# A change to a kernel

A Trainium2 kernel in Tile. Each change is traced through the code before it is run; then its result is given, and at the end why.

## The inputs

The reference program's inputs, by name, type and shape:

~~~text
x: float32 [32, 128, 512]
ctx_2048: float32 [32, 128, 512]
L0_attn_Wq: float32 [512, 512]
L0_attn_Wk: float32 [512, 512]
L0_attn_Wv: float32 [512, 512]
L0_attn_Wo: float32 [512, 512]
L0_xattn_gamma: float32 []
L0_ffn_w1: float32 [2048, 512]
L0_ffn_b1: float32 [2048]
L0_ffn_ln_g: float32 [2048]
L0_ffn_ln_b: float32 [2048]
L0_ffn_w2: float32 [512, 2048]
L0_ffn_b2: float32 [512]
~~~

## The kernel

This version passes the check below. Parts that the changes do not touch are left out, as marked.

~~~python
from contextlib import ExitStack
import heapq
import numpy as np
import concourse.bass as bass
import concourse.tile as tile
from concourse import mybir
from concourse.masks import make_identity
from concourse._compat import with_exitstack
F32 = mybir.dt.float32
F32R = mybir.dt.float32r
BF16 = mybir.dt.bfloat16
FP8 = mybir.dt.float8e4
# ... lines 13 to 16 left out
AX = mybir.AxisListType
PSUM = bass.MemoryType.PSUM
DRAM = bass.MemoryType.DRAM
P = 128
NB = 32
S = 128
D = 512
NH = 16
HD = D // NH
XH = 8
XD = S // XH
DI = 2048
NC = D // P
NI = DI // P
# ... lines 31 to 40 stand in the diff
    c = np.zeros((P, NCONST), np.float32)
    inv = (1.0 / np.float32(10000.0) ** (np.arange(0, HD, 2, dtype=np.float32) / np.float32(HD))).astype(np.float32)
    ang = np.outer(np.arange(S, dtype=np.float32), inv).astype(np.float32).astype(np.float64)
    c[:, COSQ:COSQ + 16] = np.cos(ang) / np.sqrt(HD)
    c[:, SINQ:SINQ + 16] = np.sin(ang) / np.sqrt(HD)
    c[:, COSK:COSK + 16] = np.cos(ang)
    c[:, SINK:SINK + 16] = np.sin(ang)
    return c
# ... lines 49 to 55 stand in the diff
        self.left, self.free_at = 0, 0.0
        self.readers, self.writers = [], []
class Op:
    __slots__ = ("kind", "engine", "cost", "fn", "deps", "bufs", "new", "at", "rel", "prio", "end", "lat")
class Plan:
    LAG = 0.2
    SAME = {"DVE": 0.13, "Pool": 0.1}
    slack = 0.1
# ... lines 64 to 68 left out
    def buf(self, tag, name=None):
        n, hist, count, pool, shape, dtype, ring = self.tags[tag]
        self.tags[tag][2] += 1
        name = name or f"{tag}_{count}"
        def make(k):
            if ring:
                return ring[k % n]
            return pool.tile(list(shape), dtype, tag=tag, name=name, bufs=n)
        return Buf(tag, make)
    def op(self, kind, cost, fn, ins=(), outs=(), prio=0.0, lat=None, rel=0.0, join=False):
        o = Op()
        o.kind, o.engine, o.cost, o.fn, o.end = kind, kind.split(".")[0], cost, fn, None
        o.at, o.prio = prio, prio + self.off.get(kind, self.off.get("Pool" + kind[kind.index("."):], 0.0))
        o.rel = rel
        o.lat = self.LAG if lat is None else lat
        o.deps, o.new = [], []
        o.bufs = list(dict.fromkeys(list(ins) + list(outs)))
        for b in ins:
            o.deps += b.writers
        for b in outs:
            if not b.writers:
                o.new.append(b)
            if not join:
                o.deps += b.writers + b.readers
        o.deps = list(dict.fromkeys(o.deps))
        for b in ins:
            b.readers.append(o)
        for b in outs:
            b.writers.append(o)
        for b in o.bufs:
            b.left += 1
        self.kinds.setdefault(kind, []).append(o)
# ... lines 101 to 103 left out
                if o.at >= at - 1e-6:
                    o.at -= by
                    o.prio -= by
    def start(self, o):
        t = max(self.free.get(o.engine, 0.0), o.rel)
        for d in o.deps:
# ... lines 110 to 121 stand in the diff
        self.free = {}
        first = len(self.nc.cur_bb.bb.instructions)
        heads = {k: 0 for k in self.kinds}
        while heads:
            best = None
            for k, i in heads.items():
                o = self.kinds[k][i]
                t = self.start(o)
                if t is not None:
                    key = (int(t / self.slack), o.prio)
# ... lines 132 to 134 left out
            _, t, o = best
            for b in o.new:
                hist = self.tags[b.tag][1]
                b.t = b.make(len(hist))
                hist.append(b)
            o.fn()
            o.end = t + o.cost
            self.free[o.engine] = o.end
            for b in o.bufs:
                b.left -= 1
                b.free_at = max(b.free_at, o.end + (o.lat if o.lat > self.LAG else 0.0))
            heads[o.kind] += 1
            if heads[o.kind] == len(self.kinds[o.kind]):
                del heads[o.kind]
                if o.kind in then:
                    then[o.kind]()
        prev = {}
        for i in list(self.nc.cur_bb.bb.instructions)[first:]:
# ... lines 153 to 159 left out
def decoder_kernel(ctx: ExitStack, tc: tile.TileContext, x, xT, cx, cxT, wqkT, wvT, woT, gamma,
                   w1T, b1, ln_g, ln_b, w2T, b2, cst, out):
    nc = tc.nc
    def pool(stack, name, bufs=1, **kw):
        return stack.enter_context(tc.tile_pool(name=name, bufs=bufs, **kw))
    const = pool(ctx, "const")
# ... lines 166 to 173 stand in the diff
    nc.gpsimd.memset(none, -1.0)
    gam = const.tile([P, 1], F32, tag="gam", name="gam")
    w1q = const.tile([P, NC, DI], FP8, tag="w1q", name="w1q")
    w2q = const.tile([P, NI, D], FP8, tag="w2q", name="w2q")
# ... lines 178 to 186 stand in the diff
        small = pool(st1, "sma")
        ps = pool(st1, "psa", 2, space=PSUM)
        st2 = ExitStack()
        wqkv = pool(st2, "wqkv", side="right")
        pl = Plan(nc, tc, OFF1)
        NB1 = C1['nb']
        cs = wts.tile([P, NCONST], F32, tag="cs", name="cs")
# ... lines 194 to 203 stand in the diff
                                pattern=[[-1, S]], channel_multiplier=1)
        vring = [wts.tile([P, NC * XH, 2 * XD], F32, tag=f"v1{i}", name=f"v1{i}") for i in range(2)]
        for t in vring:
# ... lines 207 to 213 stand in the diff
                ("oh", 2, (P, NC, S), F32R), ("ol", 2, (P, NC, S), F32R), ("ya", 2, (P, D), F32),
                ("x1", 2, (P, D), F32)):
            pl.tag(name, n, pa, shape, dtype)
        pl.tag("v1", 2, ring=vring)
        pl.tag("w", 4, ring=(None,) * 4)
        for name, shape in (("nm", (P, 4)), ("den", (P, 4)), ("rd", (P, 4)), ("st", (P, 6)), ("mv", (P, 2)),
                            ("rsa", (P, 1)), ("rs", (P, 1)), ("nm1", (P, 1)), ("wtot", (P, 1)), ("wsc", (P, 1))):
            pl.tag(name, 4, small, shape)
        for name, n in (("mm", C1['mm']), ("tr", C1['tr']), ("sc", C1['sc']), ("po", C1['po'])):
            pl.tag(name, n, ps, (P, D))
        pl.tag("part", 2, wts, (P, 16))
        def dma(kind, fn, kb, ins=(), outs=(), prio=0.0, rel=0.0):
            pl.op("SP." + kind, max(0.55, kb / 340), fn, ins, outs, prio, 2.2 + kb / 340, rel)
        def split_weight(name, wts, src, cols):
            hi = wts.tile([P, NC, cols], F32R, tag=f"{name}h", name=f"{name}h")
            lo = wts.tile([P, NC, cols], F32R, tag=f"{name}l", name=f"{name}l")
            halves = []
            for j in range(cols // 512):
                sl = slice(j * 512, (j + 1) * 512)
                w = pl.buf("w")
                halves.append(w)
                def part(c, sl=sl, w=w):
                    t = pl.buf("wst")
                    dma("w", lambda: nc.sync.dma_start(t.t, src[:, c, sl]), 262, (), (t,), -1.0)
# ... lines 238 to 241 left out
                    pl.op("DVE.wl", 0.6, lambda: nc.vector.tensor_tensor(
                        lo[:, c, sl], t.t, hi[:, c, sl].bitcast(F32), ALU.subtract), (t,), (w,), -1.0)
                for c in range(NC):
                    part(c)
            return hi, lo, halves
        def en(e):
            return nc.vector if e == "DVE" else nc.gpsimd
        def cp(e):
            return nc.scalar.copy if e == "ACT" else nc.vector.tensor_copy
        XS, ROT, PV, QK, PT, OH, X1 = {}, {}, {}, {}, {}, {}, {}
        def load(b):
            at = b
            XS[b] = xt, xs = pl.buf("xt"), pl.buf("xs")
            dma("x", lambda: nc.sync.dma_start(xt.t, xT[b]), 262, (), (xt,), at, (b - 1.5) * 17.8)
            dma("x", lambda: nc.sync.dma_start(xs.t, x[b]), 262, (), (xs,), at, (b - 0.5) * 17.8)
        def project(kind, pq, parts, w, sl, wb, prio):
            steps = [(a, t, c) for a, t in ((0, 0), (1, 0), (0, 1)) for c in range(NC)]
            m = C1['pc']
            for i in range(0, 12, m):
                def mm(i=i):
                    for k in range(i, i + m):
                        a, t, c = steps[k]
# ... lines 264 to 287 stand in the diff
            pl.op(e + ".ct", 0.4 if e == "DVE" else 1.9, lambda: en(e).tensor_scalar(
                v1.t[:, :, 0:XD], t2.t, 1.0, None, ALU.mult), (t2,), (v1,), at)
            dma("cv", lambda: nc.sync.dma_start(c_d[b], v1.t), 512, (v1,), (), at)
        def stage_q(b):
            at = b
            xt, xs = XS[b]
            xh, xl = pl.buf("xh"), pl.buf("xl")
            e = C1['xhe']
            pl.op(e + ".xh", 0.52 if e == "ACT" else 0.34, lambda: cp(e)(xh.t, xt.t), (xt,), (xh,), at)
            pl.op("Pool.xl", 1.225, lambda: nc.gpsimd.tensor_tensor(xl.t, xt.t, xh.t.bitcast(F32), ALU.subtract),
                  (xt, xh), (xl,), at)
            ROT[b] = []
            for side, (co, so) in enumerate(((COSQ, SINQ), (COSK, SINK))):
                rope(b, side, co, so, xh, xl, at + 0.2 * side)
            pv, v = pl.buf("mm"), pl.buf("v")
            project("qkv", pv, (xh, xl), wv, slice(0, D), wv[2][0], at + 0.4)
            pl.op("ACT.v", 0.48, lambda: nc.scalar.copy(v.t, pv.t), (pv,), (v,), at + 0.4)
            PV[b] = v
        def rope(b, side, co, so, xh, xl, at):
            pq, ra, rb = pl.buf("mm"), pl.buf("ra"), pl.buf("rb")
            project("qkv", pq, (xh, xl), wqk, slice(side * D, (side + 1) * D), wqk[2][side], at)
            cos = cs[:, co:co + 16].unsqueeze(1).to_broadcast([P, 2 * NH, 16])
            sin = cs[:, so:so + 16].unsqueeze(1).to_broadcast([P, NH, 16])
            def products():
                v4 = pq.t.rearrange("p (h t f) -> p h t f", t=2, f=16)
                nc.vector.tensor_tensor(ra.t.rearrange("p h t f -> p (h t) f"),
                                        pq.t.rearrange("p (g f) -> p g f", f=16), cos, ALU.mult)
                nc.vector.tensor_tensor(rb.t[:, :, 0, :], v4[:, :, 1, :], sin, ALU.mult)
                nc.vector.tensor_tensor(rb.t[:, :, 1, :], v4[:, :, 0, :], sin, ALU.mult)
            pl.op("DVE.rope", 1.3, products, (pq,), (ra, rb), at)
            def sums():
                nc.gpsimd.tensor_tensor(ra.t[:, :, 0, :], ra.t[:, :, 0, :], rb.t[:, :, 0, :], ALU.subtract)
                nc.gpsimd.tensor_tensor(ra.t[:, :, 1, :], ra.t[:, :, 1, :], rb.t[:, :, 1, :], ALU.add)
            pl.op("Pool.rope", 1.38, sums, (ra, rb), (ra,), at)
            ROT[b].append(ra)
        def stage_s(b):
            at = b
            qk = []
            for side in range(2):
                def turn(side=side):
                    pt, t, ra = pl.buf("tr"), pl.buf("qkT"), ROT[b][side]
                    def tr():
                        r = ra.t.rearrange("p h t f -> p (h t f)")
                        for c in range(NC):
                            nc.tensor.transpose(pt.t[:, c * P:(c + 1) * P], r[:, c * P:(c + 1) * P], ident)
                    pl.op("PE.qkT", 0.44, tr, (ra,), (pt,), at)
                    e = C1['qke']
                    pl.op(e + ".qkT", 0.48 if e == "ACT" else 0.6, lambda: cp(e)(
                        t.t.rearrange("p a b -> p (a b)"), pt.t), (pt,), (t,), at)
                    qk.append(t)
                turn()
            qT, kT = qk
            PT[b] = []
            def head(h):
                p = at + 0.2 + 0.15 * h
                r = slice(32 * h, 32 * h + 32)
                sc, nm, pr, den, rd = pl.buf("sc"), pl.buf("nm"), pl.buf("pr"), pl.buf("den"), pl.buf("rd")
                def scores():
                    for c in range(NC):
                        nc.tensor.matmul(sc.t[:, c * P:(c + 1) * P], qT.t[r, c, :], kT.t[r, c, :],
                                         start=True, stop=True)
                pl.op("PE.sc", 0.875, scores, (qT, kT), (sc,), p)
                pl.op("DVE.mask", 0.6, lambda: nc.vector.tensor_tensor(
                    pr.t, sc.t.rearrange("p (a b) -> p a b", b=S), cmask.unsqueeze(1).to_broadcast([P, 4, S]), ALU.add),
                    (sc,), (pr,), p)
                pl.op("DVE.nm", 0.6, lambda: nc.vector.tensor_reduce(nm.t, pr.t, AX.X, ALU.max, negate=True),
                      (pr,), (nm,), p)
                def exps():
                    for c in range(NC):
                        nc.scalar.activation(pr.t[:, c, :], pr.t[:, c, :], AF.Exp, bias=nm.t[:, c:c + 1],
                                             accum_out=den.t[:, c:c + 1])
                pl.op("ACT.exp", 1.55, exps, (pr, nm), (pr, den), p)
                pl.op("DVE.rd", 0.1, lambda: nc.vector.reciprocal(rd.t, den.t), (den,), (rd,), p)
                e = C1['pre'][h]
                pl.op(e + ".pr", 0.6 if e == "DVE" else 1.01, lambda: en(e).tensor_tensor(
                    pr.t, pr.t, rd.t.unsqueeze(2).to_broadcast([P, 4, S]), ALU.mult), (pr, rd), (pr,), p)
                p2 = p
                pt, t = pl.buf("tr"), pl.buf("prT")
                def turn():
                    for c in range(NC):
                        nc.tensor.transpose(pt.t[:, c * P:(c + 1) * P], pr.t[:, c, :], ident)
                pl.op("PE.prT", 0.44, turn, (pr,), (pt,), p2)
                e2 = C1['prTe'][h]
                pl.op(e2 + ".prT", 0.48 if e2 == "ACT" else 0.6, lambda: cp(e2)(
                    t.t.rearrange("p a b -> p (a b)"), pt.t), (pt,), (t,), p2)
# ... lines 373 to 375 left out
        def stage_o(b):
            at = b
            po, oh, ol, v = pl.buf("po"), pl.buf("oh"), pl.buf("ol"), PV[b]
            xs = XS[b][1]
            pt = PT[b]
            def weigh():
                for c in range(NC):
                    for h in range(4):
                        n = 4 * c + h
                        nc.tensor.matmul(po.t[32 * h:32 * h + 32, c * P:(c + 1) * P], v.t[:, n * HD:(n + 1) * HD],
                                         pt[h].t[:, c, :], start=True, stop=True)
            pl.op("PE.pv", 1.2, weigh, pt + [v], (po,), at)
            pl.op("ACT.oh", 0.48, lambda: nc.scalar.copy(oh.t.rearrange("p a b -> p (a b)"), po.t), (po,), (oh,), at)
            pl.op("DVE.ol", 0.6, lambda: nc.vector.tensor_tensor(
                ol.t.rearrange("p a b -> p (a b)"), po.t, oh.t.bitcast(F32).rearrange("p a b -> p (a b)"),
                ALU.subtract), (po, oh), (ol,), at)
            py, y, x1 = pl.buf("mm"), pl.buf("ya"), pl.buf("x1")
            project("wo", py, (oh, ol), wo, slice(0, D), wo[2][0], at)
            pl.op("DVE.y", 0.6, lambda: nc.vector.tensor_tensor(y.t, py.t, xs.t, ALU.add), (py, xs), (y,), at)
            st, mv, ra, rs, nm = pl.buf("st"), pl.buf("mv"), pl.buf("rsa"), pl.buf("rs"), pl.buf("nm1")
# ... lines 396 to 399 left out
            def scale():
                nc.gpsimd.tensor_scalar(nm.t, mv.t[:, 0:1], -1.0, None, ALU.mult)
                nc.gpsimd.tensor_scalar(ra.t, mv.t[:, 1:2], 1.0, EPS, ALU.mult, ALU.add)
                nc.gpsimd.tensor_tensor(rs.t, ra.t, nhalf, ALU.pow)
            pl.op("Pool.y", 0.9, scale, (mv,), (nm, ra, rs), at)
            e = C1['lne']
# ... lines 406 to 412 stand in the diff
            def size(j):
                at = (0.5 * k + 0.2 * j / n) * C1['wl']
                t = pl.buf("wst")
                dma("wq", lambda: nc.sync.dma_start(t.t, src[:, j * 512:(j + 1) * 512]), 262, (), (t,), at, (C1["wq"] + at) * 17.8)
                pl.op("ACT.wq", 0.62, lambda: nc.scalar.activation(t.t, t.t, AF.Abs, accum_out=part.t[:, j:j + 1]),
                      (t,), (t, part), at)
            for j in range(n):
                size(j)
            at = (0.5 * k + 0.2) * C1['wl']
            pl.op("DVE.wq", 0.1, lambda: nc.vector.tensor_reduce(tot.t, part.t, AX.X, ALU.add), (part,), (tot,), at)
            pl.op("PE.wq", 0.22, lambda: nc.tensor.matmul(pt.t[:, 0:1], ones, tot.t, start=True, stop=True),
                  (tot,), (pt,), at)
            def scale():
                nc.vector.tensor_scalar(wmean[:, k:k + 1], pt.t[:, 0:1], 1.0 / (D * DI), 1e-5, ALU.mult, ALU.max)
                nc.vector.reciprocal(sc.t, wmean[:, k:k + 1])
                nc.vector.tensor_scalar(wback[:, k:k + 1], wmean[:, k:k + 1], 1e-5, None, ALU.mult)
            pl.op("DVE.wq", 0.33, scale, (pt,), (sc,), at)
            def quant(j):
                at = (0.5 * k + 0.2 + 0.3 * j / n) * C1['wl']
                t = pl.buf("wst")
                dma("wq", lambda: nc.sync.dma_start(t.t, src[:, j * 512:(j + 1) * 512]), 262, (), (t,), at, (C1["wq"] + at) * 17.8)
                pl.op("Pool.wq", 0.76, lambda: nc.gpsimd.tensor_scalar(t.t, t.t, sc.t, MAGIC, ALU.mult, ALU.add),
                      (t, sc), (t,), at)
                def step():
                    nc.vector.tensor_scalar(t.t, t.t, MAGIC, 1.0, ALU.subtract, ALU.min)
                    nc.vector.tensor_scalar(dst[:, j * 512:(j + 1) * 512], t.t, -1.0, None, ALU.max, saturate=False)
                pl.op("DVE.wq", 0.7, step, (t,), (t,), at)
# ... lines 440 to 442 left out
        wqk = split_weight("wqk", wqkv, wqkT, 2 * D)
        wv = split_weight("wv", wqkv, wvT, D)
        wo = split_weight("wo", wts, woT, D)
# ... lines 446 to 452 left out
            stage_s(b)
            stage_o(b)
        pl.slack = C1['slack']
        NQ = CFG['NQ']
        kring, qring = [], []
        def early():
# ... lines 459 to 472 stand in the diff
    pb = pool(ctx, "pb", 2)
    cb = pool(ctx, "cb")
    ps = pool(ctx, "psb", 2, space=PSUM)
    b1_b = cb.tile([P, DI], F32, tag="b1_b", name="b1_b")
    g_b = cb.tile([P, DI], F32, tag="g_b", name="g_b")
    bb_b = cb.tile([P, DI], F32, tag="bb_b", name="bb_b")
    b2_b = cb.tile([P, D], F32, tag="b2_b", name="b2_b")
    magic = cb.tile([P, 1], F32, tag="magic", name="magic")
    nc.gpsimd.memset(magic, MAGIC)
    pl = Plan(nc, tc, OFF2)
    NB2 = CFG['nb']
    NQ = CFG['NQ']
    for name, n, shape, dtype in (
            ("cT", CFG["cT"], (P, NC * XH, 2 * XD), F32),
            ("ex", CFG['ex'], (P, 2, D), F32), ("f", CFG["f"], (P, D), F32), ("num", CFG["num"], (P, D), F32), ("x1", CFG["x1"], (P, D), F32),
            ("rden", CFG["rden"], (P, D), F32), ("x2", CFG["x2"], (P, D), F32), ("x2b", CFG["xb"], (P, D), F32), ("q1", CFG["q1"], (P, D), FP16),
            ("q1T", 2, (P, NC, P), FP16), ("z", CFG["z"], (P, DI), F32), ("q2", 2, (P, DI), FP16),
            ("q2T", CFG["q2T"], (P, NI, P), FP16), ("t1", 1, (P, D), F32)):
        pl.tag(name, n, pb, shape, dtype)
    pl.tag("kp", NQ, ring=kring)
# ... lines 493 to 499 stand in the diff
        pl.tag(name, 4 if shape[1] > 8 else 8, sm2, shape, dtype)
    for name, n, shape in (("mx", CFG["mx"], (P, CFG["mxw"], D)), ("sT", CFG["sT"], (P, CFG["stw"], D)), ("acc", CFG['acc'], (P, D)), ("m", CFG['m'], (P, D))):
        if n:
            pl.tag(name, n, ps, shape)
    pl.tag("F", 3, dram, (XH, 2 * XD, D))
    pl.tag("rd", 3, dram, (XH, D))
    def dma(kind, fn, kb, ins=(), outs=(), prio=0.0, rel=0.0):
        pl.op("SP." + kind, max(0.55, kb / 340), fn, ins, outs, prio, 2.2 + kb / 340, rel)
    consts = []
    for i, (t, src, kb) in enumerate([
            (b1_b, b1, 1048), (b2_b, b2, 262), (g_b, ln_g, 1048), (bb_b, ln_b, 1048)]):
        pl.tag(f"const{i}", 1, ring=(t,))
# ... lines 512 to 590 stand in the diff
        return CFG['last_' + key] if last(b) else CFG[key]
    def bank(b, use):
        t = eng(b, 'bank_' + use)
        v = pl.buf(t)
        return v
    def flat(v):
        t = v.t
        return t if len(t.shape) == 2 else t.rearrange("p a b -> p (a b)")
    def width(b, use):
        t = eng(b, "bank_" + use)
        return CFG[{"mx": "mxw", "sT": "stw"}[t]] if t != "m" else 1
    def cp(e):
        return nc.scalar.copy if e == "ACT" else nc.vector.tensor_copy
    F, SS = {}, {}
    def b2_(b, g):
        at = b + 0.5 * g
        k, q, v, acc, f = K[b, g], Q[b, g], V[b], pl.buf("acc"), pl.buf("f")
# ... lines 608 to 635 stand in the diff
        at += 0.5
        e = CFG['acce']
        pl.op(e + ".acc", 0.5 if e == "ACT" else 0.6, lambda: cp(e)(f.t, acc.t), (acc,), (f,), at)
        if g == 0:
            F[b] = pl.buf("F")
        fd = F[b]
        dma("f", lambda: nc.sync.dma_start(fd.t[4 * g:4 * g + 4].rearrange("h t c -> (h t) c"), f.t), 262,
            (f,), (fd,), at)
    def scaled(e, p, o, v, sl, sc, sh, prio, ins, outs, mv=None):
        w = sl.stop - sl.start
        if e == "ACT":
            nb = pl.buf("nb")
            if mv is None:
                pl.op("Pool." + p, 0.26, lambda: nc.gpsimd.tensor_tensor(nb.t, sh.t, sc.t, ALU.mult), (sh, sc), (nb,), prio)
            else:
                pl.op("Pool." + p, 0.3, lambda: nc.gpsimd.tensor_scalar(nb.t, mv.t[:, 0:1], sc.t, -1.0, ALU.mult, ALU.mult),
                      (mv, sc), (nb,), prio)
            pl.op("ACT." + p, 0.28 + 0.000833 * w, lambda: nc.scalar.activation(
                o.t[:, sl], v.t[:, sl], AF.Identity, scale=sc.t, bias=nb.t), list(ins) + [nb], outs, prio)
        else:
            cost = 0.05 + 0.0006 * w if e == "DVE" else 0.33 + 0.000833 * w
            pl.op(e + "." + p, cost + 0.1, lambda: en(e).tensor_scalar(
                o.t[:, sl], v.t[:, sl], sh.t, sc.t, ALU.add, ALU.mult), ins, outs, prio)
    def layernorm(b, y, o, p, prio, ss=None):
        st, mv, ra, rs, nm = pl.buf("st"), pl.buf("mv"), pl.buf("rsa"), pl.buf("rs"), pl.buf("nm")
# ... lines 661 to 664 left out
        e = eng(b, 'lne')
        def scale():
            nc.gpsimd.tensor_scalar(ra.t, mv.t[:, 1:2], 1.0, EPS, ALU.mult, ALU.add)
            nc.gpsimd.tensor_tensor(rs.t, ra.t, nhalf, ALU.pow)
            if e == "Pool":
                nc.gpsimd.tensor_scalar(nm.t, mv.t[:, 0:1], -1.0, None, ALU.mult)
        pl.op("Pool." + p, 0.9 if e == "Pool" else 0.72, scale, (mv,), (nm, ra, rs) if e == "Pool" else (ra, rs), prio)
        if e == "DVE":
            pl.op("DVE." + p + "n", 0.456, lambda: nc.vector.tensor_scalar(
                o.t, y.t, mv.t[:, 0:1], rs.t, ALU.subtract, ALU.mult), (y, mv, rs), (o,), prio)
        else:
            scaled(e, p + "n", o, y, slice(0, D), rs, nm, prio, (y, nm, rs) if e == "Pool" else (y, mv, rs), (o,),
                   mv)
        if ss is not None:
            pl.op("Pool." + p, 0.33, lambda: nc.gpsimd.tensor_scalar(ss.t, mv.t[:, 1:2], rs.t, rs.t, ALU.mult, ALU.mult),
                  (mv, rs), (ss,), prio)
    def en(e):
        return nc.vector if e == "DVE" else nc.gpsimd
    def rsqrt(src, mul, add, v, ra, rs, p, prio):
        def fn():
            nc.gpsimd.tensor_scalar(ra.t, src(), mul, add, ALU.mult, ALU.add)
            nc.gpsimd.tensor_tensor(rs.t, ra.t, nhalf, ALU.pow)
        pl.op("Pool." + p, 0.73, fn, (v,), (ra, rs), prio)
    def final(b):
        at = b
        f = F.pop(b)
        den, num, x1, rd, rden = pl.buf("den"), pl.buf("num"), pl.buf("x1"), pl.buf("rd"), pl.buf("rden")
        dma("fd", lambda: nc.sync.dma_start(den.t, f.t[:, XD, :].rearrange("h (a c) -> h a c", c=32)), 16, (f,), (den,), at)
        dma("fn", lambda: nc.sync.dma_start(num.t, f.t[:, 0:XD, :]), 262, (f,), (num,), at)
        dma("fx", lambda: nc.sync.dma_start(x1.t, x1_d[b]), 262, (), (x1,), at, 30.0 * b + 15.0)
        def recip():
            nc.vector.reciprocal(den.t, den.t)
            nc.vector.tensor_scalar(den.t, den.t, gam, None, ALU.mult)
        pl.op("DVE.rd", 0.5, recip, (den,), (den,), at)
        dma("fr", lambda: nc.sync.dma_start(rd.t.rearrange("h (a c) -> (h a) c", c=32), den.t), 16, (den,), (rd,), at)
        dma("fb", lambda: nc.sync.dma_start(rden.t, rd.t.unsqueeze(1).to_broadcast([XH, XD, D])), 262, (rd,), (rden,), at)
        X2[b] = x2 = pl.buf("x2")
        e0 = eng(b, "y0e")
        pl.op(e0 + ".y", 0.62 if e0 == "DVE" else 1.225, lambda: en(e0).tensor_tensor(num.t, num.t, rden.t, ALU.mult), (num, rden), (num,), at)
        e = eng(b, 'ye')
        pl.op(e + ".y", 0.62 if e == "DVE" else 1.225, lambda: en(e).tensor_tensor(num.t, num.t, x1.t, ALU.add),
              (num, x1), (num,), at)
        SS[b] = pl.buf("ssv") if CFG["ssv"] else None
        layernorm(b, num, x2, "y", at, SS[b])
    def scales(b, ss, am, n, k, c, dq, p, prio):
        ra, rs, top = pl.buf("rsa"), pl.buf("rs"), pl.buf("top")
        on_dve = eng(b, 'sce') == "DVE"
        def root():
            nc.gpsimd.tensor_scalar(ra.t, ss.t, 1e-10 / n, 1e-10 * EPS, ALU.mult, ALU.add)
            nc.gpsimd.tensor_tensor(rs.t, ra.t, nhalf, ALU.pow)
            nc.gpsimd.tensor_tensor(ra.t, ra.t, rs.t, ALU.mult)
        pl.op("Pool." + p, 0.9, root, (ss,), (ra, rs), prio)
        def fn():
            e = nc.vector if on_dve else nc.gpsimd
            e.tensor_scalar(top.t, am.t, ra.t, 1.0 / 127.0, ALU.max, ALU.mult)
            if on_dve:
                nc.vector.reciprocal(c.t, top.t)
            else:
                nc.gpsimd.tensor_tensor(c.t, top.t, none, ALU.pow)
            e.tensor_scalar(dq.t, top.t, wback[:, k:k + 1], rs.t, ALU.mult, ALU.mult)
        pl.op(f"{'DVE' if on_dve else 'Pool'}.{p}m", 0.46 if on_dve else 1.1, fn, (am, ra, rs), (top, c, dq), prio)
    Z = {}
    def steps(mode, p, o, v, c, t, prio, ins, w):
        if mode[0] == "m":
            e = {"a": "ACT", "d": "DVE", "p": "Pool"}[mode[1]]
            def fn():
                if e == "ACT":
                    nc.scalar.activation(t.t, v.t, AF.Identity, scale=c.t, bias=magic)
                else:
                    en(e).tensor_scalar(t.t, v.t, c.t, MAGIC, ALU.mult, ALU.add)
# ... lines 735 to 741 left out
        while lo < len(mode):
# ... lines 743 to 746 left out
            def fn(e=e, sl=sl):
                i = o.t.bitcast(I16)[:, sl]
                if e == "ACT":
                    nc.scalar.activation(i, v.t[:, sl], AF.Copy, scale=c.t)
                else:
                    nc.vector.tensor_scalar(i, v.t[:, sl], c.t, None, ALU.mult)
# ... lines 753 to 755 left out
    def up_(b):
        at = b
# ... lines 758 to 771 left out
        pl.op(e4 + ".x2b", 0.62 if e4 == "DVE" else 1.225, lambda: en(e4).tensor_tensor(x2b.t, x2.t, b2_b, ALU.add), (x2, consts[-3]), (x2b,), at)
        pl.op("SP.q1T", 0.75, lambda: nc.sync.dma_start_transpose(q1T.t, q1.t), (q1,), (q1T,), at, 2.7)
        z, zs, nmu = pl.buf("z"), pl.buf("zs"), pl.buf("nmu")
        W = width(b, "z")
        def up(n):
            pz = bank(b, "z")
            sl = slice(n * 512, (n + W) * 512)
            def mm():
# ... lines 780 to 790 left out
        at = bs[-1]
# ... lines 792 to 797 left out
        bufs = [v for z in zz for v in z[:2]]
        pl.op("ACT.gelu", (2.56 if last(bs[-1]) else 3.84) + 3.7 * len(bs), gelu, bufs, bufs, at)
    def down_(b):
        at = b
        z, zs, nmu, x2b = Z.pop(b)
        zm = eng(b, 'zm')
        parts = len(zm)
# ... lines 805 to 807 left out
        q2, ra, rs, zv = pl.buf("q2"), pl.buf("rsa"), pl.buf("rs"), pl.buf("ss")
# ... lines 809 to 822 left out
                pl.op(e + kind, 0.148 + 0.0021 * w if e == "Pool" else 0.05 + 0.00105 * w, lambda: en(e).tensor_tensor(
                    t(), t(), other[:, sl], op), src, (zc,), at)
# ... lines 825 to 845 left out
        at = b
# ... lines 847 to 854 left out
        py = bank(b, "py")
        def down(n):
            def mm():
# ... lines 858 to 880 left out
    pl.slack = CFG['slack']
    pl.boost(NB2 - CFG["tb2"], CFG["boost"])
    end = pl.run()
def kernel(x, ctx_2048, L0_attn_Wq, L0_attn_Wk, L0_attn_Wv, L0_attn_Wo, L0_xattn_gamma,
# ... lines 885 to 887 left out
    def rows(w):
# ... lines 889 to 894 left out
    wq, wk = np.asarray(L0_attn_Wq)[split], np.asarray(L0_attn_Wk)[split]
# ... lines 896 to 924 left out
~~~

## The check

Each version is built for the chip and then run in the instruction-level simulator with its race detector on. The run must end, and the outputs must be finite and agree with the reference within bounds. A version can fail by a data race, a semaphore race, a deadlock, NaN or inf, wrong values, a read of memory that it has not written, or a refusal by the build. The simulator fills memory that was never written with NaN and refuses most reads of bytes that still belong to an earlier tile. Tile gives a tile its slot at its first write; tiles of one tag take their slots in the order in which the code first writes them, while other ready work may be reordered; a deadlock over slots is found when the kernel is built.

## Change 1, to the kernel above

~~~diff
--- before.py
+++ after.py
@@ -31,10 +31,9 @@
 EPS = 1e-5
 MAGIC = 12582912.0
 NEG = -1e30
-Q_PARTS = (0, 1, 2, 0, 1, 0)
-K_PARTS = (0, 0, 0, 1, 1, 2)
-NPR = 6 * XD
-NROW = NPR + 3
+NPR = 3 * XD
+NROW = NPR + 1
+HALF = 64
 COSQ, SINQ, COSK, SINK = 0, 16, 32, 48
 NCONST = 64
 def constants():
@@ -49,7 +48,7 @@
 CFG = dict(y0e='Pool', x2be='Pool', q2T=1, q1=2, tb2=5, boost=1.0, bank_mT='mx', bank_q1T='m', bank_z='m', bank_q2T='mx', bank_py='m', early=5, gm=1, ssv=1, NQ=4, cT=3, f=2, num=1, x1=2, rden=2, x2=2, nb=32, mx=3, sT=3, acc=1, m=1, ex=8, mTe='DVE', acce='ACT', q1e='ACT', q2e='ACT', mse='Pool', lne='Pool', ye='Pool', sce='Pool', mxw=1, stw=1, pair=1, z=3, xb=3, slack=0.126, last_mse='DVE', last_lne='DVE', last_ye='Pool', last_sce='DVE', last_y0e='Pool', last_bank_mT='sT', last_bank_q1T='m', last_bank_z='m', last_bank_q2T='mx', last_bank_py='sT', zm='APPP', last_zm='F', q1m='mp', q2m='ad', last_q1m='mp', last_q2m='d')
 OFF2 = {'Pool.zt': 32.97, 'Pool.zb': 10.12, 'SP.q1T': -33.89, 'SP.q2T': -25.03, 'SP.const': 8.3, 'x.kq': 7.58, 'SP.v': 6.3, 'PE.mx': 32.55, 'DVE.mx': 46.29, 'Pool.ms': -11.15, 'PE.mT': -51.04, 'DVE.mT': -18.04, 'SP.m': -65.66, 'PE.sT': -34.55, 'ACT.ex': -64.48, 'PE.pv': 35.35, 'ACT.acc': -108.33, 'SP.f': 28.74, 'SP.fd': 34.31, 'SP.fn': -21.32, 'SP.fx': -30.95, 'DVE.rd': -5.27, 'SP.fr': -64.53, 'SP.fb': -9.3, 'Pool.y': -5.46, 'DVE.y': -83.63, 'DVE.c1': 49.52, 'Pool.c1': -87.98, 'Pool.x2b': 9.33, 'PE.c1': 38.82, 'DVE.z': -130.28, 'ACT.gelu': 43.8, 'DVE.nmu': -9.46, 'ACT.sq': 102.74, 'Pool.zn': 16.77, 'ACT.sq2': 71.51, 'DVE.am2': 94.88, 'Pool.c2': -54.15, 'DVE.q2': -34.78, 'PE.c2': 62.57, 'DVE.c3': 95.97, 'Pool.c3': -68.79, 'SP.out': -62.35, 'SP.kq': 54.02, 'DVE.zn': 19.87, 'DVE.q2a': -3.2, 'DVE.ms': 82.72, 'DVE.zb': 34.45, 'ACT.q2a': 7.79, 'Pool.q1a': -75.82, 'DVE.q1': 41.56, 'Pool.yn': 0.05, 'Pool.c1m': 7.06, 'ACT.zt': -9.94, 'Pool.c2m': -14.95, 'Pool.c3n': 10.85, 'DVE.yn': 22.22, 'DVE.c1m': 4.44, 'DVE.c2m': -7.16, 'DVE.c3n': 10.04}
 OFF1 = {'SP.x': 3.12, 'SP.cx': 4.72, 'SP.ct': 8.52, 'SP.cv': -13.69, 'SP.cs': -11.87, 'ACT.cs': 2.7, 'DVE.cs': 25.9, 'DVE.ct': 10.41, 'PE.qkT': -39.01, 'DVE.qkT': -7.36, 'PE.sc': -16.57, 'DVE.mask': 34.8, 'DVE.nm': -47.02, 'ACT.exp': 5.85, 'DVE.rd': -15.34, 'Pool.pr': -13.29, 'DVE.pr': 28.52, 'PE.prT': 2.36, 'ACT.prT': -3.06, 'DVE.prT': 14.25, 'Pool.x1': -14.6, 'Pool.xs': 0.3, 'PE.pv': -2.1, 'ACT.oh': -9.63, 'DVE.ol': -7.39, 'PE.wo': 4.68, 'DVE.y': -11.41, 'Pool.y': -9.68, 'SP.x1': -7.64, 'ACT.xs': 13.17, 'DVE.xs': 21.5, 'SP.xs': -7.93, 'SP.wq': 17.35, 'DVE.wq': 12.04, 'PE.wq': 1.17, 'ACT.wq': 1.99, 'Pool.wq': 24.28, 'SP.w': -53.54, 'ACT.w': 11.91, 'DVE.wl': 21.09, 'DVE.w': -38.83, 'Pool.xl': 20.71, 'PE.qkv': 0.45, 'DVE.rope': -1.68, 'Pool.rope': -29.92, 'ACT.v': -15.97, 'ACT.xh': -44.41, 'Pool.cs': -9.71}
-C1 = dict(xs=4, pr=5, prT=7, ra=3, qkT=4, sp=3, spr=2, xhe='ACT', lne='Pool', s1e='Pool', s2e='ACT', cxl=-0.5, wq=3.0, nb=32, wst=4, mm=3, tr=3, sc=1, po=1, pc=4, spe='DVE', cte='DVE', qke='DVE', pre=['DVE', 'Pool', 'Pool', 'Pool'], prTe=['DVE', 'ACT', 'ACT', 'ACT'], wl=24.0, slack=0.02)
+C1 = dict(xs=4, pr=5, prT=7, ra=3, qkT=4, sp=3, xhe='ACT', lne='Pool', cxl=-0.5, wq=3.0, nb=32, wst=4, mm=3, tr=3, sc=1, po=1, pc=4, cs_hi='ACT', cs_lo='Pool', xs_hi='ACT', xs_lo='DVE', cte='DVE', qke='DVE', pre=['DVE', 'Pool', 'Pool', 'Pool'], prTe=['DVE', 'ACT', 'ACT', 'ACT'], wl=24.0, slack=0.02)
 class Buf:
     def __init__(self, tag, make):
         self.tag, self.make, self.t = tag, make, None
@@ -110,12 +109,15 @@
             if d.end is None:
                 return None
             t = max(t, d.end + (self.SAME.get(o.engine, 0.0) if d.engine == o.engine and d.lat <= self.LAG else d.lat))
+        more = {}
         for b in o.new:
             n, hist = self.tags[b.tag][:2]
-            if len(hist) >= n:
-                if hist[-n].left:
+            i = len(hist) + more.get(b.tag, 0) - n
+            more[b.tag] = more.get(b.tag, 0) + 1
+            if i >= 0:
+                if i >= len(hist) or hist[i].left:
                     return None
-                t = max(t, hist[-n].free_at + self.LAG)
+                t = max(t, hist[i].free_at + self.LAG)
         return t
     def run(self, then=()):
         then = dict(then)
@@ -166,8 +168,6 @@
     dram = pool(ctx, "dram", 1, space=DRAM)
     ident = const.tile([P, P], F32, tag="ident", name="ident")
     make_identity(nc, ident)
-    identb = const.tile([P, P], BF16, tag="identb", name="identb")
-    nc.vector.tensor_copy(identb, ident)
     nhalf = const.tile([P, 1], F32, tag="nhalf", name="nhalf")
     nc.gpsimd.memset(nhalf, -0.5)
     none = const.tile([P, 1], F32, tag="none", name="none")
@@ -178,9 +178,19 @@
     wmean = const.tile([P, 2], F32, tag="wmean", name="wmean")
     wback = const.tile([P, 2], F32, tag="wback", name="wback")
     x1_d = [dram.tile([P, D], F32, tag=f"x1d{b}", name=f"x1d{b}") for b in range(NB)]
-    q_d = [dram.tile([6, XD, XH, D], BF16, tag=f"qd{b}", name=f"qd{b}") for b in range(NB)]
+    q_d = [dram.tile([2, XD, XH, D], F32, tag=f"qd{b}", name=f"qd{b}") for b in range(NB)]
     c_d = [dram.tile([P, NC * XH, 2 * XD], F32, tag=f"cd{b}", name=f"cd{b}") for b in range(NB)]
-    k_d = [dram.tile([6, XD, XH, D], BF16, tag=f"kd{b}", name=f"kd{b}") for b in range(NB)]
+    k_d = [dram.tile([2, XD, XH, D], F32, tag=f"kd{b}", name=f"kd{b}") for b in range(NB)]
+    def fetch(t, d, g, keys):
+        rows = t.bitcast(F32).rearrange("(p r) j c -> p r j c", p=2)
+        src = d[:, :, 4 * g:4 * g + 4, :].rearrange("s t (p j) c -> p (s t) j c", p=2)
+        for p in range(2):
+            if keys:
+                nc.sync.dma_start(rows[p, 0:XD], src[p, 0:XD])
+                nc.sync.dma_start(rows[p, XD:NPR], src[p])
+            else:
+                nc.sync.dma_start(rows[p, 0:2 * XD], src[p])
+                nc.sync.dma_start(rows[p, 2 * XD:NPR], src[p, 0:XD])
     with ExitStack() as st1:
         wts = pool(st1, "wts")
         pa = pool(st1, "pa", 2)
@@ -194,10 +204,8 @@
         nc.sync.dma_start(cs, cst)
         ones = wts.tile([P, P], F32, tag="ones", name="ones")
         nc.gpsimd.memset(ones, 1.0)
-        oneb = wts.tile([P, 3 * 4 * D // P], BF16, tag="oneb", name="oneb")
-        nc.gpsimd.memset(oneb, 1.0)
-        ones_d = dram.tile([3, 4, D], BF16, tag="ones", name="ones_d")
-        nc.sync.dma_start(ones_d.rearrange("s h c -> (s h c)").rearrange("(p n) -> p n", p=P), oneb)
+        ones_d = dram.tile([1, 2, D], F32, tag="ones", name="ones_d")
+        nc.sync.dma_start(ones_d.rearrange("s h c -> (s h c)").rearrange("(p n) -> p n", p=P), ones[:, 0:2 * D // P])
         cmask = wts.tile([P, S], F32, tag="cmask", name="cmask")
         nc.gpsimd.memset(cmask, 0.0)
         nc.gpsimd.affine_select(out=cmask, in_=cmask, compare_op=ALU.is_ge, fill=NEG, base=0,
@@ -207,7 +215,7 @@
             nc.gpsimd.memset(t[:, :, XD:], 1.0)
         for name, n, shape, dtype in (
                 ("xt", 2, (P, NC, S), F32), ("xs", C1["xs"], (P, D), F32), ("wst", C1['wst'], (P, 512), F32),
-                ("sp", C1["sp"], (P, 3, D), BF16), ("spr", C1["spr"], (P, D), F32), ("cx", 2, (P, D), F32),
+                ("sp", C1["sp"], (P, 2, D), F32R), ("cx", 2, (P, D), F32),
                 ("ct", 2, (P, NC * XH, XD), F32), ("xh", 2, (P, NC, S), F32R), ("xl", 2, (P, NC, S), F32R),
                 ("ra", C1["ra"], (P, NH, 2, 16), F32), ("rb", 2, (P, NH, 2, 16), F32), ("v", 2, (P, D), F32),
                 ("qkT", C1["qkT"], (P, NC, S), F32), ("pr", C1["pr"], (P, 4, S), F32), ("prT", C1["prT"], (P, 4, S), F32),
@@ -264,24 +272,20 @@
                         nc.tensor.matmul(pq.t, parts[a].t[:, c, :], w[t][:, c, sl], start=k == 0, stop=k == 11)
                 used = [parts[0]] + ([parts[1]] if i + m > 4 else [])
                 pl.op("PE." + kind, 0.216 * m, mm, used + [wb], (pq,), prio)
-        def split3(kind, v, dst, parts, prio):
-            sp, r = pl.buf("sp"), pl.buf("spr")
-            e = C1['spe']
+        def split2(kind, v, dst, prio):
+            sp = pl.buf("sp")
+            e, e1 = C1[kind + '_hi'], C1[kind + '_lo']
             pl.op(f"{e}.{kind}", 0.48 if e == "ACT" else 0.34, lambda: cp(e)(sp.t[:, 0, :], v.t), (v,), (sp,), prio)
-            e1, e2 = C1['s1e'], C1['s2e']
-            pl.op(f"{e1}.{kind}", 0.6 if e1 == "DVE" else 1.225, lambda: en(e1).tensor_tensor(
-                r.t, v.t, sp.t[:, 0, :], ALU.subtract), (v, sp), (r,), prio)
-            pl.op(f"{e2}.{kind}", 0.52 if e2 == "ACT" else 0.34, lambda: cp(e2)(sp.t[:, 1, :], r.t), (r,), (sp,), prio)
-            pl.op(f"DVE.{kind}", 0.6, lambda: nc.vector.tensor_tensor(sp.t[:, 2, :], r.t, sp.t[:, 1, :], ALU.subtract),
-                  (r, sp), (sp,), prio)
-            for s, k in enumerate(parts):
-                dma(kind, lambda s=s, k=k: nc.sync.dma_start(dst[s].rearrange("t h c -> h t c"), sp.t[:, k, :]), 131,
+            pl.op(f"{e1}.{kind}l", 0.6 if e1 == "DVE" else 1.225, lambda: en(e1).tensor_tensor(
+                sp.t[:, 1, :], v.t, sp.t[:, 0, :].bitcast(F32), ALU.subtract), (v, sp), (sp,), prio)
+            for s in range(2):
+                dma(kind, lambda s=s: nc.sync.dma_start(dst[s].rearrange("t h c -> h t c"), sp.t[:, s, :].bitcast(F32)), 262,
                     (sp,), (), prio)
         def context(b):
             at = b
             t = pl.buf("cx")
             dma("cx", lambda: nc.sync.dma_start(t.t, cx[b]), 262, (), (t,), at, (b - C1["cxl"]) * 17.8)
-            split3("cs", t, k_d[b], K_PARTS, at)
+            split2("cs", t, k_d[b], at)
             t2, v1 = pl.buf("ct"), pl.buf("v1")
             dma("ct", lambda: nc.sync.dma_start(t2.t, cxT[b]), 262, (), (t2,), at, (b - C1["cxl"]) * 17.8)
             e = C1['cte']
@@ -406,7 +410,7 @@
             pl.op(e + ".x1", 0.46 if e == "DVE" else 0.76, lambda: en(e).tensor_scalar(
                 x1.t, y.t, nm.t, rs.t, ALU.add, ALU.mult), (y, nm, rs), (x1,), at)
             dma("x1", lambda: nc.sync.dma_start(x1_d[b], x1.t), 262, (x1,), (), at)
-            split3("xs", x1, q_d[b], Q_PARTS, at)
+            split2("xs", x1, q_d[b], at)
         def quantize_weights(k, src, dst):
             n = NC * DI // 512
             part, tot, sc, pt = pl.buf("part"), pl.buf("wtot"), pl.buf("wsc"), pl.buf("tr")
@@ -459,14 +463,15 @@
             st2.close()
             qk = pool(ctx, "qk", side="right")
             for i in range(NQ):
-                k = qk.tile([NROW, 4, D], BF16, tag=f"kp{i}", name=f"kp{i}")
-                q = qk.tile([NROW, 4, D], BF16, tag=f"qp{i}", name=f"qp{i}")
+                k = qk.tile([P, 2, D], F32R, tag=f"kp{i}", name=f"kp{i}")
+                q = qk.tile([P, 2, D], F32R, tag=f"qp{i}", name=f"qp{i}")
                 kring.append(k)
                 qring.append(q)
-                nc.sync.dma_start(k[NPR:NROW], ones_d)
-                for t, d in ((k, k_d), (q, q_d))[:2 if i < min(CFG['early'], NQ) else 0]:
-                    nc.sync.dma_start(t[0:NPR], d[i // 2][:, :, 4 * (i % 2):4 * (i % 2) + 4, :].rearrange(
-                        "s t h c -> (s t) h c"))
+                for p in range(2):
+                    nc.sync.dma_start(k[HALF * p + NPR:HALF * p + NROW].bitcast(F32), ones_d)
+                if i < min(CFG['early'], NQ):
+                    fetch(k, k_d[i // 2], i % 2, True)
+                    fetch(q, q_d[i // 2], i % 2, False)
         end = pl.run({"PE.qkv": early})
     nc.sync.dma_start(gam, gamma.partition_broadcast(P))
     sm2 = pool(ctx, "smb")
@@ -493,7 +498,7 @@
     pl.tag("qp", NQ, ring=qring)
     pl.tag("zq", 64, ring=[None] * 64)
     for name, shape, dtype in (
-            ("mt", (P, 16 * CFG["gm"]), F32), ("ms", (P, 3, 16 * CFG["gm"]), BF16), ("mr", (P, 16 * CFG["gm"]), F32), ("mT", (48 * CFG["gm"], P), BF16),
+            ("mt", (P, 16), F32), ("mT", (16, P), F32R),
             ("den", (P, 32), F32), ("st", (P, 6), F32), ("mv", (P, 2), F32), ("rsa", (P, 1), F32),
             ("rs", (P, 1), F32), ("ss", (P, 1), F32), ("am", (P, 1), F32), ("c", (P, 1), F32), ("dq", (P, 1), F32),
             ("top", (P, 1), F32), ("nm", (P, 1), F32), ("nb", (P, 1), F32), ("ssv", (P, 1), F32), ("zs", (P, 2), F32), ("nmu", (P, 1), F32)):
@@ -512,79 +517,47 @@
         consts.append(pl.buf(f"const{i}"))
         dma("const", lambda t=t, src=src: nc.sync.dma_start(t, src.partition_broadcast(P)), kb, (), (consts[-1],), 1.0,
             24.0 + 5.0 * i)
-    def bf(buf):
-        return flat(buf).bitcast(BF16)
     Q, K, V, X2 = {}, {}, {}, {}
     def load(b):
         at = b
         for g in range(2):
             K[b, g], Q[b, g] = k, q = pl.buf("kp"), pl.buf("qp")
-            h = slice(4 * g, 4 * g + 4)
-            first = 2 * b + g < min(CFG['early'], NQ)
-            def fetch(t, d, h=h, first=first):
-                if not first:
-                    nc.sync.dma_start(t.t[0:NPR], d[b][:, :, h, :].rearrange("s t h c -> (s t) h c"))
-            if first:
+            if 2 * b + g < min(CFG['early'], NQ):
                 pl.op("x.kq", 0.0, lambda: None, outs=(k, q), prio=-100.0, lat=0.0)
                 continue
-            dma("kq", lambda k=k, fetch=fetch: fetch(k, k_d), 393, outs=(k,), prio=at, rel=30.0 * b - 40.0)
-            dma("kq", lambda q=q, fetch=fetch: fetch(q, q_d), 393, outs=(q,), prio=at, rel=30.0 * b - 40.0)
+            dma("kq", lambda k=k, g=g: fetch(k.t, k_d[b], g, True), 393, outs=(k,), prio=at, rel=30.0 * b - 40.0)
+            dma("kq", lambda q=q, g=g: fetch(q.t, q_d[b], g, False), 393, outs=(q,), prio=at, rel=30.0 * b - 40.0)
         V[b] = v = pl.buf("cT")
         dma("v", lambda: nc.sync.dma_start(v.t, c_d[b]), 512, outs=(v,), prio=at + 0.5, rel=30.0 * b)
-    MT = {}
     def b1_(b, g):
         at = b + 0.5 * g
-        k, q = K[b, g], Q[b, g]
-        GM = CFG['gm']
-        if g % GM == 0:
-            MT[b] = pl.buf("mt")
-        mt, o = MT[b], 16 * (g % GM)
-        W = CFG['mxw']
-        def unit(h, qc):
-            sc = pl.buf("mx")
-            p = at + 0.5 * (4 * h + qc) / 16
+        k, q, mt = K[b, g], Q[b, g], pl.buf("mt")
+        def unit(j, qc):
+            scs = [pl.buf("mx") for _ in range(2)]
+            p = at + 0.5 * (4 * j + qc) / 8
             def scores():
-                for j in range(W):
-                    nc.tensor.matmul(sc.t[:, j, :], q.t[0:NPR, h, (qc + j) * P:(qc + j + 1) * P], k.t[0:NPR, h, :],
-                                     start=True, stop=True)
-            pl.op("PE.mx", 0.225 * W, scores, (q, k), (sc,), p)
-            i = o + 4 * h + qc
-            pl.op("DVE.mx", 0.064 + 0.534 * W, lambda: nc.vector.tensor_reduce(mt.t[:, i:i + W], sc.t, AX.X, ALU.max),
-                  (sc,), (mt,), p, join=True)
-        for h in range(4):
-            for qc in range(0, NC, W):
-                unit(h, qc)
-        if g % GM == GM - 1:
-            shift(b, range(g - GM + 1, g + 1), mt, at + 0.5)
-    def shift(b, gs, mt, at):
-        ms, mr, mT, pt = pl.buf("ms"), pl.buf("mr"), pl.buf("mT"), bank(b, 'mT')
-        n = 16 * len(gs)
-        def parts_v():
-            nc.vector.tensor_scalar(ms.t[:, 0, :], mt.t, -1.0, None, ALU.mult)
-            nc.vector.scalar_tensor_tensor(mr.t, mt.t, -1.0, ms.t[:, 0, :], ALU.mult, ALU.subtract)
-            nc.vector.tensor_copy(ms.t[:, 1, :], mr.t)
-            nc.vector.tensor_tensor(ms.t[:, 2, :], mr.t, ms.t[:, 1, :], ALU.subtract)
-        def parts_p():
-            nc.gpsimd.tensor_scalar(ms.t[:, 0, :], mt.t, -1.0, None, ALU.mult)
-            nc.gpsimd.tensor_tensor(mr.t, mt.t, ms.t[:, 0, :], ALU.add)
-            nc.gpsimd.tensor_scalar(ms.t[:, 1, :], mr.t, -1.0, None, ALU.mult)
-            nc.gpsimd.tensor_tensor(mr.t, mr.t, ms.t[:, 1, :], ALU.add)
-            nc.gpsimd.tensor_scalar(ms.t[:, 2, :], mr.t, -1.0, None, ALU.mult)
-        if eng(b, 'mse') == "DVE":
-            pl.op("DVE.ms", 0.75, parts_v, (mt,), (ms, mr), at)
-        else:
-            pl.op("Pool.ms", 1.45, parts_p, (mt,), (ms, mr), at)
-        pl.op("PE.mT", 0.06, lambda: nc.tensor.transpose(
-            bf(pt)[0:3 * n, 0:P], ms.t.rearrange("p a b -> p (a b)"), identb), (ms,), (pt,), at)
-        pl.op(f"{CFG['mTe']}.mT", 0.16, lambda: cp(CFG['mTe'])(mT.t, bf(pt)[0:3 * n, 0:P]), (pt,), (mT,), at)
-        def store(i, q):
-            def fn():
-                for s in range(3):
-                    nc.sync.dma_start(q.t[NPR + s:NPR + s + 1].rearrange("p h (a c) -> p (h a) c", c=P),
-                                      mT.t[n * s + 16 * i:n * s + 16 * i + 16])
-            pl.op("SP.m", 1.5, fn, (mT,), (q,), at, 2.2)
-        for i, g in enumerate(gs):
-            store(i, Q[b, g])
+                for h, sc in enumerate(scs):
+                    r = slice(HALF * h, HALF * h + NPR)
+                    nc.tensor.matmul(flat(sc), q.t[r, j, qc * P:(qc + 1) * P], k.t[r, j, :], start=True, stop=True)
+            pl.op("PE.mx", 0.3, scores, (q, k), scs, p)
+            for h, sc in enumerate(scs):
+                i = 8 * h + 4 * j + qc
+                pl.op("DVE.mx", 0.598, lambda sc=sc, i=i: nc.vector.tensor_reduce(
+                    mt.t[:, i:i + 1], flat(sc), AX.X, ALU.max), (sc,), (mt,), p, join=True)
+        for j in range(2):
+            for qc in range(NC):
+                unit(j, qc)
+        shift(b, q, mt, at + 0.5)
+    def shift(b, q, mt, at):
+        mT, pt = pl.buf("mT"), bank(b, 'mT')
+        pl.op("PE.mT", 0.12, lambda: nc.tensor.transpose(flat(pt)[0:16, 0:P], mt.t, ident), (mt,), (pt,), at)
+        pl.op("DVE.mT", 0.2, lambda: nc.vector.tensor_scalar(mT.t, flat(pt)[0:16, 0:P], -1.0, None, ALU.mult),
+              (pt,), (mT,), at)
+        def fn():
+            for p in range(2):
+                nc.sync.dma_start(q.t[HALF * p + NPR:HALF * p + NROW].bitcast(F32).rearrange("p j (a c) -> p (j a) c", c=P),
+                                  mT.t[8 * p:8 * p + 8].bitcast(F32))
+        pl.op("SP.m", 1.1, fn, (mT,), (q,), at, 2.2)
     def last(b):
         return b >= NB2 - CFG['tb2']
     def eng(b, key):
@@ -608,28 +581,24 @@
         def unit(lc):
             exs = []
             p = at + 0.5 * lc / NC
-            SW = CFG['stw']
-            def half(hp):
+            def pair(j):
                 ex = pl.buf("ex")
                 exs.append(ex)
-                for j in range(0, 2, SW):
-                    quarter(hp, j, ex)
-            def quarter(hp, j, ex):
-                sc = pl.buf("sT")
+                scs = [pl.buf("sT") for _ in range(2)]
                 def scores():
-                    for i in range(SW):
-                        h = 2 * hp + j + i
-                        nc.tensor.matmul(sc.t[:, i, :], k.t[:, h, lc * P:(lc + 1) * P], q.t[:, h, :],
-                                         start=True, stop=True)
-                pl.op("PE.sT", 0.22 * SW, scores, (k, q), (sc,), p)
-                pl.op("ACT.ex", 0.052 + 0.426 * SW, lambda: nc.scalar.activation(
-                    ex.t[:, j:j + SW, :], sc.t, AF.Exp, scale=1.0 / XD ** 0.5), (sc,), (ex,), p, join=True)
-            half(0)
-            half(1)
+                    for h, sc in enumerate(scs):
+                        r = slice(HALF * h, HALF * h + NROW)
+                        nc.tensor.matmul(flat(sc), k.t[r, j, lc * P:(lc + 1) * P], q.t[r, j, :], start=True, stop=True)
+                pl.op("PE.sT", 0.3, scores, (k, q), scs, p)
+                for h, sc in enumerate(scs):
+                    pl.op("ACT.ex", 0.478, lambda h=h, sc=sc: nc.scalar.activation(
+                        ex.t[:, h, :], flat(sc), AF.Exp, scale=1.0 / XD ** 0.5), (sc,), (ex,), p, join=True)
+            pair(0)
+            pair(1)
             def weigh():
                 for h in range(4):
                     nc.tensor.matmul(acc.t[32 * h:32 * h + 32, :], v.t[:, XH * lc + 4 * g + h, :],
-                                     exs[h // 2].t[:, h % 2, :], start=lc == 0, stop=lc == NC - 1)
+                                     exs[h % 2].t[:, h // 2, :], start=lc == 0, stop=lc == NC - 1)
             pl.op("PE.pv", 0.95, weigh, exs + [v], (acc,), p)
         for lc in range(NC):
             unit(lc)
~~~

### Trace

1. Diff inventory, in order.
 - Constants: `NPR` 96 to 48, `NROW` 49, `HALF = 64`; part tables removed.
 - `C1`: `spr`, `spe`, `s1e`, `s2e` go; `cs_hi`, `cs_lo`, `xs_hi`, `xs_lo` come.
 - `Plan.start`: counts several new buffers of one tag in one op.
 - `identb` removed.
 - `q_d`, `k_d`: F32 `[2, 16, 8, 512]`; new `fetch`.
 - `oneb` removed; `ones_d` is F32 `[1, 2, 512]`, filled from `ones`.
 - Tag `sp` is `(P, 2, D)` F32R; `spr` removed.
 - `split3` becomes `split2`, called in `context` and for `x1`.
 - `early`: rings `[P, 2, D]` F32R.
 - Tag `mT` reshaped; `ms`, `mr` removed; `bf` removed.
 - `load`, `b1_`, `shift`, `b2_` rewritten for two row halves.

2. `start`. For `scs` of two `mx` buffers and n = 3, with len(hist) = 0 the indices are -3 and -2: free. At len 2 they are -1 and 0, so `hist[0].left` must be zero. At len 3 they are 0 and 1. The second index reaches len(hist) only with n = 1, and `mx` and `sT` both have 3. `run` makes the tiles in `o.new` order, and `scores` writes them in the same order h = 0, 1, so creation and first write agree. Can two-slot demand stall the plan? Each slot is released by one `DVE.mx` or `ACT.ex` that needs only its own matmul op and `mt` or `ex`; `PE.mT` holds its slot only until `DVE.mT`. No holder waits for a second slot while holding a first, since both are taken at once.

3. `split2`. Keys `cs_hi`, `cs_lo`, `xs_hi`, `xs_lo` all exist. The first op writes `sp.t[:, 0, :]` on ACT. The second reads `v.t` and the F32 view of plane 0 and writes plane 1, on Pool for cs and DVE for xs; it lists `sp` in both ins and outs. Both are SBUF only, so Pool's lack of PSUM access is no obstacle here. Two DMAs read planes 0 and 1. The source view `.bitcast(F32)` matches the F32 DRAM side, so no casting DMA goes out on the sync queue. DRAM slice `dst[s]` is [16, 8, 512], turned to [8, 16, 512] against 128 rows of 512: 65536 elements each way.

4. `fetch`. `rows` is [2, 64, 2, 512]. The source merges s (stride 65536) with t (stride 4096, count 16): 16 × 4096 = 65536, so the merge is exact. Heads 4g + 2p + j split as (p j). Keys: rows 0-15 hi, rows 16-47 hi then lo. Queries: rows 0-31 hi then lo, rows 32-47 hi. The products are hi·hi, lo·hi and hi·lo, which is what `project` sums. Each destination takes its partitions from dim 0, as the Trainium skill's SBUF page asks: p is indexed away into a start at 0 or 64.

5. Are all operand rows written? `PE.mx` reads rows 0-47 and 64-111, all from `fetch`. `PE.sT` reads 0-48 and 64-112. Key rows 48 and 112 come from `ones_d` in `early` for each of the four ring tiles, and no fetch touches them again. Query rows 48 and 112 come from `SP.m`. Rows 49-63 and 113-127 are never read. `ones[:, 0:2 * D // P]` is 128 × 8 = 1024 = 1 × 2 × 512, read after its memset.

6. Early path: i = 0..3 fetches `k_d[0]`, `k_d[0]`, `k_d[1]`, `k_d[1]` with g = 0, 1, 0, 1. `load` skips exactly 2b + g < 4. Block b = 2 reuses ring entry 0 after the readers of b = 0. In `load` the lambdas pass `k.t` and bind g by default, and b is a function argument.

7. Max path. Column i = 8h + 4j + qc: the first is 0, (1, 0, 2) gives 10, the last is 15. All 16 are filled once, with `join=True` on one in-order kind, so the allocation by the first op precedes the rest. The transpose of F32 [128, 16] with `ident` gives [16, 128] in a 2 KiB bank. `DVE.mT` reads `flat(pt)` from PSUM and writes F32R in SBUF. `SP.m` moves rows 8p..8p+7, in (j, qc) order, to partition 64p + 48 viewed as (j a) c with a = 4: 8 × 128 against 8 × 128. For p = 1 the rows are 8-15 and the target partition is 112.

8. Is one rounded shift enough where three parts stood before? The shift is the same number for all keys of a query, and both the weighted sum and the ones columns of `v1` use the same exponentials, so it cancels in the ratio. Rounding only moves the exponent slightly from zero, far from overflow.

9. Head mapping in `b2_`. `exs[j].t[:, p, :]` holds head 2p + j. `weigh` reads `exs[h % 2].t[:, h // 2, :]`: h = 1 gives j = 1, p = 0; h = 2 gives j = 0, p = 1. With `v.t[:, XH * lc + 4 * g + h, :]` this agrees with step 4.

10. PSUM. Row tiles starting at 0 and 64 may run together, and different row tiles must not write one bank at once, as the Trainium skill's PSUM page warns. Here each of the pair has its own buffer, and each of `mx` 3, `sT` 3, `acc` 1, `m` 1 fills one bank, eight in all. When unit 1 puts h = 1 into the bank that h = 0 of unit 0 used, the `DVE.mx` read lies between, and slot reuse waits on it. `start=True` clears only its own bank.

11. Order of query-tile writes: `SP.m` has q in outs without join, so it follows the fetch and the `PE.mx` reads in the plan; the `PE.sT` ops read q after it. Tile derives the real waits from the accesses.

12. Space. Ring tiles are 2 × 512 × 4 = 4096 bytes, as 4 × 512 × 2 was. `sp` plus `spr` was 9216 + 4096; `sp` is now 12288. Nothing grows.

13. Operand rules. F32R matmuls with 512 moving columns already run in `project`; new are a start at partition 64 with 48 or 49 rows, and F32R tiles whose bytes arrive by an F32-viewed DMA. Start 64 is among the allowed 0/32/64/96. The bytes hold values already produced as F32R in `sp`, or 1.0, so they are numerically sound. Whether the builder demands an F32R-typed producer, the Trainium skill does not say.

14. Removed names `bf`, `identb`, `ms`, `mr`: no printed line still uses them. Lines 758 to 880 are partly left out, and the verdict does not rest on them.

15. Weighing: no race, unwritten row, wrong head map or slot cycle was found. The riskiest new access is the pair of row-tile matmuls, closed by `scs = [pl.buf("mx") for _ in range(2)]` giving separate banks. The residual doubt is a build check on F32R operands filled by DMA. The forecast is a pass.

Verdict before the run: it passes the check (chance of passing: 75 in 100).

### Result

The version passed the check.

## Why change 1 passed

A near version deadlocked:

~~~text
DeadlockException: Deadlock detected!
Tile sT_115_9437 (needed by I-9439, InstMatmult from kernel.py::588) is waiting for a slot of tag 'sT' of pool 'psb' (bufs=3); all of that tag's slots are held by sT_112_9429, sT_113_9430, sT_114_9436.
If the tiles on a line above must be live at the same time, raise bufs= for their tag or give some of them another tag.
  line 887, in kernel: with tile.TileContext(nc) as tc:
~~~

From that version to this one:

~~~diff
--- before.py
+++ after.py
@@ -110,10 +110,13 @@
                 return None
             t = max(t, d.end + (self.SAME.get(o.engine, 0.0) if d.engine == o.engine and d.lat <= self.LAG else d.lat))
+        more = {}
         for b in o.new:
             n, hist = self.tags[b.tag][:2]
-            if len(hist) >= n:
-                if hist[-n].left:
+            i = len(hist) + more.get(b.tag, 0) - n
+            more[b.tag] = more.get(b.tag, 0) + 1
+            if i >= 0:
+                if i >= len(hist) or hist[i].left:
                     return None
-                t = max(t, hist[-n].free_at + self.LAG)
+                t = max(t, hist[i].free_at + self.LAG)
         return t
     def run(self, then=()):
~~~

The most fragile place is an op that takes two new buffers of one tag: `pl.op("PE.sT", 0.3, scores, (k, q), scs, p)` with `scs = [pl.buf("sT") for _ in range(2)]` over three slots.

The near version tested only `hist[-n].left`, the same entry for both. With 114 entries in `hist` and n = 3 it looked at `sT_111` twice, while the second tile, `sT_115`, needs the slot of `sT_112`. The planner could so emit the pair `sT_114`, `sT_115` before the `ACT.ex` that reads `sT_112`. The message fits: `sT_115_9437` waits, and 112, 113 and 114 hold the slots. Likely that reader stands later in the planned order; the message does not name it, and the ordering code after `prev = {}` is left out.

In this version `i = len(hist) + more.get(b.tag, 0) - n` gives 111 and then 112, and `if i >= len(hist) or hist[i].left` refuses until both are read. The rule, one distinct freed slot per new buffer before emission, comes from the code. In the starting kernel the old test was enough, since the printed ops took one new buffer of a tag each.

A deadlock found in the build yields no program for a chip.

The trace in hindsight. The forecast was right. Step 2 decided it, computing both slot indices and the n = 1 limit.

Step 2 is false in "Each slot is released by one `DVE.mx` or `ACT.ex`", even with its `PE.mT` exception: `py = bank(b, "py")` with `last_bank_py='sT'` puts another user on the `sT` tag in the last blocks.

Step 12 is false in "Nothing grows": an `mT` slot goes from 128 × 2 = 256 to 128 × 4 = 512 bytes a partition, though over all slots the 4 × 256 = 1024 bytes added equal the 8 × 96 + 4 × 64 = 1024 that `ms` and `mr` free.

Step 13 is false in "The bytes hold values already produced as F32R in `sp`, or 1.0": query rows 48 and 112 hold the shift, which `DVE.mT` produces as F32R in `mT`.

The pass settles step 13's doubt for this kernel: the build accepts these F32R operands, filled by F32-viewed DMAs from `q_d`, `k_d`, `ones_d` and `mT`. Steps 11 and 14 rest on Tile's tracking and on left-out lines. Chip behaviour of the row-tile pairs is not run.

To carry over. When an op starts to take several new buffers of one tag, check that the planner tests a different old slot for each of them and that the tag has at least that many slots.
